# A change to a kernel

A Trainium2 kernel in raw Bass. Each change is traced through the code before it is run; then its result is given, and at the end why.

## The inputs

The reference program's inputs, by name, type and shape:

~~~text
x: float32 [2, 512, 1024]
ctx_4096: float32 [2, 1024, 1024]
L0_attn_attn_qkvw: float32 [1024, 3072]
L0_attn_attn_qkvb: float32 [3072]
L0_attn_attn_ow: float32 [1024, 1024]
L0_attn_attn_ob: float32 [1024]
L0_xattn_x1_scale: float32 [1]
L0_xattn_x1_zp: float32 [1]
L0_xattn_x2_scale: float32 [1]
L0_xattn_x2_zp: float32 [1]
L0_ffn_W_base: float32 [1024, 1024]
L0_ffn_b_base: float32 [1024]
L0_ffn_W_router: float32 [8, 1024]
L0_ffn_A: float32 [8, 16, 1024]
L0_ffn_B: float32 [8, 1024, 16]
~~~

## The kernel

This version passes the check below. Parts that the changes do not touch are left out, as marked.

~~~python
import concourse.bass as bass
from concourse import mybir
from concourse.alu_op_type import AluOpType as ALU
from contextlib import ExitStack
def decoder_layer(nc, xT, x, wqkv, qkvb, ow, ob, ctx_in, scales, wbT, bb, art, bt, out):
    f32, f32r, bf16, u32 = mybir.dt.float32, mybir.dt.float32r, mybir.dt.bfloat16, mybir.dt.uint32
    ACT = mybir.ActivationFunctionType
    AX = mybir.AxisListType.X
    P = 128
    H = x.shape[1]
    TOK = x.shape[0]
    NB = ctx_in.shape[0]
    S = TOK // NB
    KT = H // P
    HD = 32
    HPG = P // HD
    G = H // P
    QT = S // P
    NS = HPG * QT
    UNITS = G * NB
    SM_SCALE = float(HD) ** -0.5
    NE = 8
    ER = art.shape[2] - NE
    R = ER // NE
    SCALING = 32.0 / R
    EPS = 1e-5
    QMAX = 255.0
    MAGIC = 1.5 * 2.0 ** 23
    PACK_HI2, PACK_LO, SHIFT = HD, 2 * HD, 3 * HD
    NT = TOK // P
    PACK_INC = 6 * 16
    es = ExitStack()
    with es:
        KB = 1024
        base = 16512
        def at(name, off, shape, dt):
            return nc.alloc_sbuf_tensor_at(name, shape, dt, offset=base + int(off * KB))
# ... lines 38 to 40 left out
        w_hi = at("w_hi", 64, [P, 3, KT, P], f32r)
        w_lo = at("w_lo", 76, [P, 3, KT, P], f32r)
        w_raw = at("w_raw", 88, [P, 3, KT, P], f32)
# ... lines 44 to 50 left out
        v_nat = at("v_nat", 172, [P, 2, QT, P], f32)
        vT = at("vT", 176, [P, S], f32)
# ... lines 53 to 57 left out
        ident = at("ident", 190, [P, P], f32)
# ... lines 59 to 62 left out
        ob_sb = at("ob_sb", 200, [P, H], f32)
# ... lines 64 to 99 left out
        banks = [es.enter_context(nc.psum_tensor(f"bank{i}", [P, 512], f32)) for i in range(8)]
        PROJ0, PROJ1, ST0, CTX = 0, 1, 4, 6
        MAX = (2, 3, 7)
        def rows_bank(s):
            return PROJ1 if isinstance(s, int) and s == UNITS else PROJ0
# ... lines 105 to 108 left out
        def context_bank(u):
            return PROJ0 if isinstance(u, int) and u == UNITS - 2 else CTX
        ctx_d = nc.dram_tensor("ctx_scratch", [H, TOK], f32).ap()
        c2_d = nc.dram_tensor("c2_scratch", [NB * KT, P, H], bf16).ap()
        x2_d = nc.dram_tensor("x2_scratch", [TOK, H], f32).ap()
        r_d = nc.dram_tensor("r_scratch", [NS, P], f32).ap()
# ... lines 115 to 126 left out
        sem = {n: es.enter_context(nc.semaphore(n)) for n in names}
        big_in = [[es.enter_context(nc.semaphore(f"big_in{b}_{k}")) for k in range(KT)] for b in range(NB)]
        c2_in = [es.enter_context(nc.semaphore(f"c2_in{b}")) for b in range(NB)]
        wq_in = [es.enter_context(nc.semaphore(f"wq_in{half}")) for half in range(2)]
        w_first = [es.enter_context(nc.semaphore(f"w_first{n}")) for n in (1, 2)]
        by_parity = {n: [es.enter_context(nc.semaphore(f"{n}_{q}")) for q in range(2)]
                     for n in ("a_in", "xr_in", "x2_in", "x2_out", "o_out")}
        packed = [es.enter_context(nc.semaphore(f"packed{j}")) for j in range(HPG)]
# ... lines 135 to 145 left out
        def stages(s):
            if not isinstance(s, int):
                return True, True, True
            return s < UNITS, 1 <= s <= UNITS, s >= 2
        def divides(s):
            return not isinstance(s, int) or s >= 3
        def score_slot(n):
            return 2 + (38 * n + 14) // 15
        def wait_alone(eng, semaphore, value):
            eng.wait_ge(semaphore, value)
            eng.sem_inc(sem["passed"], 1)
        def bank(i, lo=0, hi=512):
            return banks[i][:, lo:hi]
        @block.sync
        def _(sp):
            def load_x(b, k):
                sp.dma_start(big_raw[:, k, b * S:(b + 1) * S], xT[k * P:(k + 1) * P, b * S:(b + 1) * S]).then_inc(big_in[b][k], 16)
            wq_v = wqkv.rearrange("g p a k c -> g p (a k c)")
            for half in range(2):
                ks = slice(half * KT // 2, (half + 1) * KT // 2)
                sp.dma_start(w_raw[:, 0, ks], wqkv[0, :, 0, ks]).then_inc(wq_in[half], 16)
                if half == 0:
                    load_x(0, 0)
            for k in range(1, KT):
                load_x(0, k)
            sp.dma_start(bias[:, :, :], qkvb).then_inc(sem["bias_in"], 16)
            for n in (1, 2):
                sp.dma_start(w_raw[:, n], wqkv[0, :, n]).then_inc(w_first[n - 1], 16)
            for n in range(4):
                sp.dma_start(sc[:, n:n + 1], scales[n].rearrange("(a n) -> a n", a=1).to_broadcast([P, 1])).then_inc(sem["const_in"], 16)
            for k in range(KT):
                load_x(1, k)
            sp.dma_start(ob_sb[:, :], ob.rearrange("(a n) -> a n", a=1).to_broadcast([P, H])).then_inc(sem["const_w"], 16)
            def pack(s, par, j, which):
                rows = slice(j * HD, (j + 1) * HD)
                if which == "q":
                    parts = ((qp, 0, q_hi), (qp, PACK_HI2, q_lo), (qp, PACK_LO, q_hi))
                else:
                    parts = ((kp, 0, k_hi), (kp, PACK_HI2, k_hi), (kp, PACK_LO, k_lo))
                if not isinstance(s, int) or s >= 2:
                    sp.wait_ge(sem["st_mm"], NS * (s - 2) + QT * (j + 1))
                for dst, row, src in parts:
                    sp.dma_start(dst[row:row + HD, par, j, :].bitcast(f32), src[rows, :].bitcast(f32)).then_inc(packed[j], 16)
            def load_ow(h, projected):
                sp.wait_ge(sem["proj_done"], projected)
                for k in range(KT):
                    sp.dma_start(big_raw[:, k, h * S:(h + 1) * S], ow[k * P:(k + 1) * P, h * S:(h + 1) * S]).then_inc(big_in[h][k], 16)
            def load_c2(b):
                sp.wait_ge(sem["c2_out"], 16 * KT * (b + 1))
                sp.dma_start(c2[:, b], c2_d[b * KT:(b + 1) * KT].rearrange("k p n -> p k n")).then_inc(c2_in[b], 16)
            def store_context(u, q, gu):
                wait_alone(sp, sem["ctx_ok"], u + 1)
                sp.dma_start(ctx_d[bass.ds(gu * P, P), q * S:(q + 1) * S], ctxs[:, :]).then_inc(sem["ctx_out"], 16)
            def store_recip(u):
                wait_alone(sp, sem["r_row_ok"], u + 1)
                if not isinstance(u, int) or u >= 1:
                    wait_alone(sp, sem["r_in"], 16 * HPG * u)
                sp.dma_start(r_d, r_row[:, :]).then_inc(sem["r_out"], 16)
            def spread_recip(u):
# ... lines 205 to 207 left out
                for j in range(HPG):
                    sp.dma_start(r_all[j * HD:(j + 1) * HD, :], r_heads[j:j + 1, :].to_broadcast([HD, S])).then_inc(sem["r_in"], 16)
            def step(s, par, g):
                proj, maxima, finish = stages(s)
                if proj:
                    if not isinstance(s, int) or s >= 1:
                        wait_alone(sp, sem["ctxq_ok"], s)
                    sp.dma_start(c_raw[:, :], ctx_tiles[bass.ds(s, 1)].rearrange("a p n -> (a p) n")).then_inc(sem["ctxq_in"], 16)
                if proj and par == 0 and (not isinstance(s, int) or s < UNITS - 2):
                    if isinstance(s, int) and s == 0:
                        sp.wait_ge(sem["wq_lo"], 2)
                    wait_alone(sp, sem["w_split"], 3 * (g + 1) - 1)
                    sp.dma_start(w_raw[:].rearrange("p a k c -> p (a k c)"), wq_v[bass.ds(g + 1, 1)].rearrange("a p n -> (a p) n")).then_inc(sem["w_in"], 16)
                if isinstance(s, int) and s == UNITS - 1:
                    load_ow(0, 3 * s)
                if divides(s) and (not isinstance(s, int) or s < UNITS):
                    store_context(s - 3, 1 - par, g - 2 + par)
                if finish:
                    store_recip(s - 2)
                if proj:
                    wait_alone(sp, sem["lo_ok"], 2 * s + 1)
                    early = range(HPG if isinstance(s, int) and s < 2 else 2)
                    for j in early:
                        pack(s, par, j, "q")
                if finish:
                    spread_recip(s - 2)
                if proj:
                    wait_alone(sp, sem["lo_ok"], 2 * s + 2)
                    pack(s, par, 0, "k")
                    pack(s, par, 1, "k")
                    if 2 not in early:
                        pack(s, par, 2, "q")
                if maxima:
                    sp.wait_ge(sem["m_ok"], s)
                    for half in range(2):
                        sp.dma_start(qp[SHIFT + half:SHIFT + half + 1, 1 - par, :, :].rearrange("a j (t q) -> a (j t) q", q=P).bitcast(f32),
                                     m_row[:, half, :].bitcast(f32)).then_inc(sem["shift_in"], 16)
                if isinstance(s, int) and s == UNITS - 1:
                    sp.wait_ge(sem["proj_done"], 3 * UNITS)
                    load_c2(0)
                if proj:
                    pack(s, par, 2, "k")
                    if 3 not in early:
                        pack(s, par, 3, "q")
                    pack(s, par, 3, "k")
                if proj:
                    wait_alone(sp, sem["ctxq_ok"], s + 1)
                    sp.dma_start(c2_d[bass.ds(s, 1)].rearrange("a p n -> (a p) n"), c_q[:, :]).then_inc(sem["c2_out"], 16)
            step(0, 0, 0)
            step(1, 1, 0)
            step(2, 0, 1)
            step(3, 1, 1)
# ... lines 260 to 276 left out
            def load_first_tile(q):
                sp.dma_start(cx_raw[:, q, 0:KT - 1], ctx_v[:, 0:KT - 1, q * S:q * S + P]).then_inc(by_parity["a_in"][q], 16)
# ... lines 279 to 301 left out
            def load_wb(k):
                sp.dma_start(wb_raw[:, bass.ds(k, 1), :].rearrange("p a n -> p (a n)"), wbT[bass.ds(k * P, P), :]).then_inc(sem["wb_in"], 16)
# ... lines 304 to 354 left out
            for half, done in ((1, "o_second"), (0, "o_first")):
                cols = slice(half * 512, (half + 1) * 512)
                sp.wait_ge(sem[done], 1)
                sp.dma_start(out[(NB * S - P):NB * S, cols], r3[:, 1, cols]).then_inc(by_parity["o_out"][1], 16)
            for q in range(2):
                sp.wait_ge(by_parity["o_out"][q], 16 * NT // 2 + 16 * q)
        @block.tensor
        def _(pe):
            def split_mm(dst, lhs, rhs, k, last_k, first=None):
                for n, (a, b) in enumerate(((0, 0), (0, 1), (1, 0))):
                    mm = nc.tensor.matmul(dst, lhs[a], rhs[b], start=(k == 0 and n == 0) if first is None else False,
                                          stop=(k == last_k and n == 2))
                return mm
            def step(s, par, g):
                proj, maxima, finish = stages(s)
                first = isinstance(s, int) and s == 0
                cols = slice(par * S, (par + 1) * S)
                def transpose_v():
                    pe.wait_ge(sem["vT_ok"], s)
                    pe.wait_ge(sem["lo_ok"], 2 * s)
                    if not isinstance(s, int) or s >= 2:
                        pe.wait_ge(sem["m_ok"], s - 1)
                    if isinstance(s, int) and s == 1:
                        pe.wait_ge(sem["const_ok"], 1)
                    for t in range(QT):
                        mm = nc.tensor.transpose(bank(PROJ0, t * P, (t + 1) * P), vT[:, t * P:(t + 1) * P], ident[:, :])
                    mm.then_inc(sem["vt_mm"], 1)
                def project(n):
                    piece, k = n // KT, n % KT
                    dst = bank(PROJ1 if piece != 1 else PROJ0)
                    if first and piece == 0 and k in (0, KT // 2):
                        pe.wait_ge(sem["wq_lo"], 1 + 2 * k // KT)
                    elif k == 0:
                        pe.wait_ge(sem["w_split"], 3 * g + piece)
                        if piece == 0 and not first:
                            pe.wait_ge(sem["vT_ok"], s)
                        if piece == 1 and not first:
                            pe.wait_ge(sem["v_ok"], s)
                        if piece == 2:
                            pe.wait_ge(sem["lo_ok"], 2 * s + 1)
                    if isinstance(s, int) and s < NB and piece == 0:
                        pe.wait_ge(sem["x_lo_ok"], s * KT + k + 1)
                    mm = split_mm(dst, (w_hi[:, piece, k, :], w_lo[:, piece, k, :]),
                                  (big_hi[:, k, cols], big_lo[:, k, cols]), k, KT - 1)
                    if k == KT - 1:
                        mm.then_inc(sem["proj_done"], 1)
                def score(n):
                    j, t = n // QT, n % QT
                    if t == 0:
                        pe.wait_ge(packed[j], PACK_INC * s)
                    if n >= 3:
                        pe.wait_ge(sem["sum_ok"], NS * (s - 1) + n - 2)
                    elif n == 0 and (not isinstance(s, int) or s >= 2):
                        pe.wait_ge(sem["sum_ok"], NS * (s - 1))
                    nc.tensor.matmul(bank(MAX[n % 3]), qp[0:SHIFT, 1 - par, j, t * P:(t + 1) * P],
                                     kp[0:SHIFT, 1 - par, j, :], start=True, stop=True).then_inc(sem["max_mm"], 1)
                def maxima_to_rows():
                    pe.wait_ge(sem["rowmax"], NS * s)
                    if proj:
                        pe.wait_ge(sem["lo_ok"], 2 * s + 2)
                    nc.tensor.transpose(banks[rows_bank(s)][0:NS, 0:P], m_col[:, :], ident[:, :]).then_inc(sem["m_mm"], 1)
                def recip_to_rows():
                    pe.wait_ge(sem["r_ok"], s - 1)
                    if divides(s):
                        pe.wait_ge(sem["ctx_ok"], s - 2)
                    nc.tensor.transpose(banks[recip_bank(s)][0:NS, P:2 * P], r_col[:, :], ident[:, :]).then_inc(sem["r_mm"], 1)
                def score_t(n):
                    j, t = n // QT, n % QT
                    if n == 0:
                        pe.wait_ge(sem["shift_in"], 32 * (s - 1))
                        if isinstance(s, int) and s == 2:
                            pe.wait_ge(sem["plus_ok"], 1)
                    if n >= 2:
                        pe.wait_ge(sem["exp_ok"], NS * (s - 2) + n - 1)
                    nc.tensor.matmul(bank(ST0 + n % 2), kp[0:SHIFT + 2, par, j, t * P:(t + 1) * P],
                                     qp[0:SHIFT + 2, par, j, :], start=True, stop=True).then_inc(sem["st_mm"], 1)
                def context():
                    pe.wait_ge(sem["v_ok"], s - 1)
                    pe.wait_ge(sem["r_row_ok"], s - 1)
                    if isinstance(s, int) and s == UNITS:
                        pe.wait_ge(sem["v_ok"], s)
                    elif divides(s):
                        pe.wait_ge(sem["ctx_ok"], s - 2)
                    for t in range(QT):
                        pe.wait_ge(sem["exp_ok"], NS * (s - 1) - QT + t + 1)
                        for j in range(HPG):
                            mm = nc.tensor.matmul(banks[context_bank(s - 2)][j * HD:(j + 1) * HD, :], v_nat[:, par, t, j * HD:(j + 1) * HD],
                                                  probs[:, j, t, :], start=(t == 0), stop=(t == QT - 1), skip_group_check=True)
                    mm.then_inc(sem["pv_mm"], 1)
                def last_steps():
                    sums = 0
                    for n in range(NS):
                        if maxima:
                            score(n)
                        if n == 2:
                            recip_to_rows()
                        score_t(n)
                        if not maxima:
                            until = (n + 1) * 8 // 5 if n < 10 else 2 * KT + (n - 9) * 2 * KT // 6
                            while sums < until:
                                if sums == 0:
                                    pe.wait_ge(sem["sum_ok"], NS * UNITS)
                                if sums % (2 * KT) == 0:
                                    pe.wait_ge(c2_in[sums // (2 * KT)], 16)
                                if sums == 2 * KT:
                                    pe.wait_ge(sem["ctx_ok"], UNITS - 1)
                                column_sums(sums // (2 * KT), sums % (2 * KT))
                                sums += 1
                    if maxima:
                        maxima_to_rows()
                    context()
                if maxima:
                    transpose_v()
                if not proj:
                    last_steps()
                    return
                done = 0
                for q in range(3 * NS):
                    if proj and q % 2 == 0:
                        project(q // 2)
                    if maxima and done < NS and q == score_slot(done):
                        score(done)
                        done += 1
                    if maxima and q == 3 * NS - 3:
# ... lines 479 to 485 left out
            def column_sums(b, n):
# ... lines 487 to 489 left out
                if n == 2 * KT - 1:
                    mm.then_inc(sem["cs_mm"], 1)
            steps_of(pe, step)
            def out_project(n, par, h):
                if h == 0:
# ... lines 495 to 497 left out
                    else:
                        pe.wait_ge(sem["corr_ok"], NB)
                elif not isinstance(n, int) or n >= 1:
                    pe.wait_ge(sem["r1_ok"], n)
# ... lines 502 to 584 left out
            def experts(n, par, halves=(0, 1)):
# ... lines 586 to 588 left out
                for h in halves:
                    cols = slice(h * 512, (h + 1) * 512)
                    mm = split_mm(bank(2 * par + h), (hwT_hi[:, :], hwT_lo[:, :]), (bt_hi[:, cols], bt_lo[:, cols]), 0, 0, first=False)
                mm.then_inc(sem["c_mm" if h else "c_half"], 1)
            def last_step(n, par, i, more):
                hidden(n)
                base(n, par, 0)
                if more:
                    transpose_x2(n + 1, 1 - par, i + par)
                transpose_hw(n)
                if isinstance(n, int) and n == 0:
                    transpose_c1(NT - 1)
                base(n, par, 1, more)
                experts(n, par, (0, 1) if more else (1,))
                if isinstance(n, int) and n == 0:
                    context_product(NT - 1, 1)
# ... lines 605 to 613 left out
        def _(act):
            def split_x(b, ks):
                cols = slice(b * S, (b + 1) * S)
                for k in ks:
                    act.wait_ge(big_in[b][k], 16)
                    nc.scalar.activation(big_hi[:, k, cols], big_raw[:, k, cols], ACT.Identity).then_inc(sem["x_hi_ok"], 1)
            split_x(0, range(KT))
            act.wait_ge(sem["scale_q"], 1)
            def round_ow(h, k):
                cols = slice(h * S, (h + 1) * S)
                act.wait_ge(big_in[h][k], 32)
                nc.scalar.activation(big_hi[:, k, cols], big_raw[:, k, cols], ACT.Identity).then_inc(sem["ow_hi"], 1)
            def step(s, par, g):
                proj, maxima, finish = stages(s)
                prev = not isinstance(s, int) or s >= 1
                def exp_scores(i):
                    j, t = i // QT, i % QT
                    act.wait_ge(sem["st_mm"], NS * (s - 2) + i + 1)
                    if i == 0 and (not isinstance(s, int) or s >= 3):
                        act.wait_ge(sem["pv_mm"], s - 2)
                    nc.scalar.activation(probs[:, j, t, :], bank(ST0 + i % 2), ACT.Exp).then_inc(sem["exp_ok"], 1)
                def exp_sum(n):
                    act.wait_ge(sem["rowmax"], NS * (s - 1) + n + 1)
                    nc.scalar.activation(bank(MAX[n % 3]), bank(MAX[n % 3]), ACT.Exp, bias=m_col[:, n:n + 1],
                                         accum_out=l_col[:, 1 - par, n:n + 1]).then_inc(sem["sum_ok"], 1)
                done = 0
                for q in range(3, 3 * NS + 3):
                    if finish and q % 3 == 0:
                        exp_scores(q // 3 - 1)
                    if maxima and done < NS and q == (score_slot(done) + 3 if proj else 3 * done + 3):
                        exp_sum(done)
                        done += 1
                    if isinstance(s, int) and s == 0 and q in (16, 33):
                        split_x(1, range(5) if q == 16 else range(5, KT))
                    if isinstance(s, int) and s == UNITS - 1 and q % 3 == 0 and q // 3 > NS - KT:
                        round_ow(0, q // 3 - 1 - (NS - KT))
                    if isinstance(s, int) and s == UNITS + 1 and q == 21:
                        split_first_tile(0)
                    if isinstance(s, int) and s == UNITS + 1 and q == 39:
                        split_last_group(0)
                if proj:
                    act.wait_ge(sem["proj_done"], 3 * s + 3)
                    if prev:
                        wait_alone(act, sem["vt_mm"], s)
                    nc.scalar.activation(vT[:, :], bank(PROJ1), ACT.Identity,
                                         bias=bias[:, bass.ds(g, 1), 2:3].rearrange("p a b -> p (a b)")).then_inc(sem["vT_ok"], 1)
            step(0, 0, 0)
            step(1, 1, 0)
# ... lines 662 to 669 left out
            def split_first_tile(q):
                act.wait_ge(sem["st_mm"], NS * (UNITS - 1 + q))
                act.wait_ge(by_parity["a_in"][q], 16)
                nc.scalar.activation(cx_hi[q][:, 0:KT - 1].rearrange("p k c -> p (k c)"),
                                     cx_raw[:, q, 0:KT - 1].rearrange("p k c -> p (k c)"), ACT.Identity).then_inc(sem["cx_hi_ok"], 1)
            def split_last_group(q):
                act.wait_ge(sem["cx7_in"], 16 * (q + 1))
                nc.scalar.activation(cx_hi[q][:, KT - 1, :], cx_raw[:, q, KT - 1, :], ACT.Identity).then_inc(sem["cx7_hi"], 1)
            step(UNITS + 1, 1, G)
            def split_cx(n, par, i):
                act.wait_ge(by_parity["a_in"][par], 16 * (i + 1))
                if not isinstance(n, int) or n >= 2:
                    act.wait_ge(sem["a_mm"], n - 1)
                nc.scalar.activation(cx_hi[par][:].rearrange("p k c -> p (k c)"), cx_raw[:, par].rearrange("p k c -> p (k c)"), ACT.Identity).then_inc(sem["cx_hi_ok"], 1)
            def copy_c1T(m, q):
                act.wait_ge(sem["tr_mm"], m + 1)
# ... lines 686 to 753 left out
            def last_step(n, par, more):
                if not isinstance(n, int) or n >= 2:
                    exp_logits(n)
                if more:
                    copy_x2T(n + 1, 1 - par)
                if isinstance(n, int) and n == 0:
                    copy_c1T(NT - 1, 1)
                    scale_product(NT - 1, 1)
                    exp_logits(1)
                    normalise(1, qtmp[:, 1, :], x1s[:, 1, :], "nm2", "x2_ok", NT - 1)
                act.wait_ge(sem["nm3"], n + 1)
                if not more:
                    nc.scalar.activation(r3[:, par, 0:512], r3[:, par, 0:512], ACT.Identity, scale=mv[:, 0, 2:3], bias=mv[:, 0, 3:4]).then_inc(sem["o_first"], 1)
                    return
                nc.scalar.activation(r3[:, par, :], r3[:, par, :], ACT.Identity, scale=mv[:, 0, 2:3], bias=mv[:, 0, 3:4]).then_inc(sem["o_ok"], 1)
            last_step(0, 0, True)
            last_step(1, 1, True)
# ... lines 771 to 776 left out
        def _(pool):
            def split_w(g_next, piece, done):
                if done is None:
                    pool.wait_ge(w_first[piece - 1], 16)
                else:
                    pool.wait_ge(sem["w_in"], 16 * g_next)
                if done is not None:
                    wait_alone(pool, sem["proj_done"], done)
                if piece == 0:
                    nc.gpsimd.tensor_scalar(w_raw[:, 0], w_raw[:, 0], SM_SCALE, 0.0, ALU.mult, ALU.add).then_inc(sem["w_scaled"], 1)
                    wait_alone(pool, sem["w_scaled"], g_next)
                nc.gpsimd.tensor_scalar(w_hi[:, piece], w_raw[:, piece], 1.0, 0.0, ALU.mult, ALU.add).then_inc(sem["w_hi_ok"], 1)
                pool.wait_ge(sem["w_hi_ok"], 3 * g_next + piece)
                nc.gpsimd.tensor_tensor(w_lo[:, piece], w_raw[:, piece], w_hi[:, piece].bitcast(f32), ALU.subtract).then_inc(sem["w_split"], 1)
            nc.gpsimd.memset(ident[:, :], 0.0).then_inc(sem["idb_ok"], 1)
            nc.gpsimd.memset(onesb[:, :], 1.0).then_inc(sem["idb_ok"], 1)
            nc.gpsimd.memset(consts[:, 0:1], -0.5).then_inc(sem["idb_ok"], 1)
            nc.gpsimd.iota(iota[:, :], [[1, NE]], channel_multiplier=0, allow_small_or_imprecise_dtypes=True).then_inc(sem["idb_ok"], 1)
            pool.wait_ge(sem["idb_ok"], 4)
            nc.gpsimd.affine_select(out=ident[:, :], in_=ident[:, :], compare_op=ALU.not_equal, fill=1.0,
                                    base=0, pattern=[[-1, P]], channel_multiplier=1).then_inc(sem["idb_ok"], 1)
            pool.wait_ge(sem["idb_ok"], 5)
            nc.gpsimd.tensor_copy(identb[:, :], ident[:, :]).then_inc(sem["const_ok"], 1)
            split_w(0, 1, None)
            split_w(0, 2, None)
            def step(s, par, g):
                proj, maxima, finish = stages(s)
                split = proj and par == 1 and (not isinstance(s, int) or s < UNITS - 1)
                if proj:
                    wait_alone(pool, sem["ctxq_in"], 16 * (s + 1))
                    if isinstance(s, int) and s == 0:
                        pool.wait_ge(sem["sc_ok"], 3)
                    nc.gpsimd.tensor_scalar(c_raw[:, :], c_raw[:, :], sc[:, 6:7], sc[:, 3:4], ALU.mult, ALU.add).then_inc(sem["ctxq_1"], 1)
                if split:
                    split_w(g + 1, 0, 3 * s + 1)
                    split_w(g + 1, 1, 3 * s + 2)
                    split_w(g + 1, 2, 3 * s + 3)
            steps_of(pool, step)
            def residual(par, i):
                pool.wait_ge(by_parity["xr_in"][par], 16 * (i + 1))
                nc.gpsimd.tensor_tensor(xres[:, par, :], xres[:, par, :], ob_sb[:, :], ALU.add).then_inc(sem["xr_ok"], 1)
            def rstd(ve, ok, n, row):
                pool.wait_ge(sem[ve], n)
                nc.gpsimd.tensor_tensor(mv[:, row, 2:3], mv[:, row, 1:2], consts[:, 0:1], ALU.pow).then_inc(sem[ok], 1)
            def split_wb(h, k):
                cols = slice(h * 512, (h + 1) * 512)
                pool.wait_ge(sem["wb_hi"], h * KT + k + 1)
                nc.gpsimd.tensor_tensor(big_lo[:, k, cols], wb_raw[:, k, cols], big_hi[:, k, cols].bitcast(f32), ALU.subtract).then_inc(sem["wb_lo_odd"], 1)
            def tail_step(n, par, i):
                more = not isinstance(n, int) or n < NT
# ... lines 827 to 829 left out
                        pool.wait_ge(sem["const_w"], 16)
# ... lines 831 to 859 left out
            def last_step(n, par, i):
                pool.wait_ge(by_parity["x2_in"][par], 16 * (i + 1))
                if not isinstance(n, int) or n >= 2:
                    pool.wait_ge(sem["r3_ok"], n - 1)
                nc.gpsimd.tensor_tensor(xb[:, par, :], x2s[:, par, :], bb_sb[:, :], ALU.add).then_inc(sem["xb_ok"], 1)
                if isinstance(n, int) and n == 0:
                    tail_step(NT, 0, NT // 2)
                rstd("ve3", "rstd3", n + 1, 0)
            pool.wait_ge(sem["bt_in"], 32)
            last_step(0, 0, 0)
            last_step(1, 1, 0)
            with pool.Fori(1, NT // 2) as i:
                last_step(2 * i, 0, i)
                last_step(2 * i + 1, 1, i)
        @block.vector
        def _(dve):
            def split_wq(half):
                ks = slice(half * KT // 2, (half + 1) * KT // 2)
                dve.wait_ge(wq_in[half], 16)
                nc.vector.tensor_scalar(w_hi[:, 0, ks], w_raw[:, 0, ks], SM_SCALE, None, ALU.mult).then_inc(sem["wq_hi"], 1)
                dve.wait_ge(sem["wq_hi"], half + 1)
                nc.vector.scalar_tensor_tensor(w_lo[:, 0, ks], w_raw[:, 0, ks], SM_SCALE, w_hi[:, 0, ks].bitcast(f32),
                                               ALU.mult, ALU.subtract).then_inc(sem["wq_lo"], 1)
            def split_x(b, ks):
                cols = slice(b * S, (b + 1) * S)
                for k in ks:
                    if b == 0 and k in (0, 2):
                        split_wq(k // 2)
                    dve.wait_ge(sem["x_hi_ok"], b * KT + k + 1)
                    nc.vector.tensor_tensor(big_lo[:, k, cols], big_raw[:, k, cols], big_hi[:, k, cols].bitcast(f32), ALU.subtract).then_inc(sem["x_lo_ok"], 1)
            split_x(0, range(KT))
            dve.wait_ge(sem["bias_in"], 16)
            nc.vector.tensor_scalar(bias[:, :, 0], bias[:, :, 0], SM_SCALE, None, ALU.mult).then_inc(sem["scale_q"], 1)
            dve.wait_ge(sem["scale_q"], 1)
            def quant_constants():
# ... lines 895 to 900 left out
                dve.wait_ge(sem["sc_ok"], 1)
                nc.vector.tensor_scalar(sc[:, 7:9], sc[:, 7:9], MAGIC, -MAGIC, ALU.add, ALU.add).then_inc(sem["sc_ok"], 1)
                dve.wait_ge(sem["sc_ok"], 2)
                nc.vector.tensor_tensor(sc[:, 9:10], sc[:, 7:8], sc[:, 1:2], ALU.subtract)
                nc.vector.tensor_tensor(sc[:, 10:11], sc[:, 8:9], sc[:, 3:4], ALU.subtract).then_inc(sem["sc_ok"], 1)
                dve.wait_ge(sem["sc_ok"], 3)
                for n in range(2):
# ... lines 908 to 910 left out
            def split_ow(h, k):
                cols = slice(h * S, (h + 1) * S)
                dve.wait_ge(sem["ow_hi"], h * KT + k + 1)
                nc.vector.tensor_tensor(big_lo[:, k, cols], big_raw[:, k, cols], big_hi[:, k, cols].bitcast(f32), ALU.subtract).then_inc(sem["ow_lo"], 1)
            def divide(u):
                dve.wait_ge(sem["r_in"], 16 * HPG * (u + 1))
                dve.wait_ge(sem["pv_mm"], u + 1)
                if not isinstance(u, int) or u >= 1:
                    dve.wait_ge(sem["ctx_out"], 16 * u)
                nc.vector.tensor_tensor(ctxs[:, :], bank(context_bank(u)), r_all[:, :], ALU.mult).then_inc(sem["ctx_ok"], 1)
# ... lines 921 to 925 left out
            def copy_recip(u):
                dve.wait_ge(sem["r_mm"], u + 1)
                if not isinstance(u, int) or u >= 1:
                    dve.wait_ge(sem["r_out"], 16 * u)
                nc.vector.tensor_copy(r_row[:, :], banks[recip_bank(u + 2)][0:NS, P:2 * P]).then_inc(sem["r_row_ok"], 1)
            def step(s, par, g):
                proj, maxima, finish = stages(s)
                begin = isinstance(s, int) and s == 0
                def low(piece):
                    hi, lo = ((q_hi, q_lo), (k_hi, k_lo))[piece]
                    wait_alone(dve, sem["proj_done"], 3 * s + piece + 1)
                    if not isinstance(s, int) or s >= 1:
                        for h in range(HPG):
                            wait_alone(dve, packed[h], PACK_INC * s)
                    nc.vector.tensor_scalar(hi[:, :], bank(PROJ1 if piece == 0 else PROJ0),
                                            bias[:, bass.ds(g, 1), piece:piece + 1].rearrange("p a b -> p (a b)"), None, ALU.add).then_inc(sem["hi_ok"], 1)
                    wait_alone(dve, sem["hi_ok"], 2 * s + piece + 1)
                    nc.vector.scalar_tensor_tensor(lo[:, :], bank(PROJ1 if piece == 0 else PROJ0),
                                                   bias[:, bass.ds(g, 1), piece:piece + 1].rearrange("p a b -> p (a b)"),
                                                   hi[:, :].bitcast(f32), ALU.add, ALU.subtract).then_inc(sem["lo_ok"], 1)
                def clip_context():
                    dve.wait_ge(sem["ctxq_1"], s + 1)
                    if not isinstance(s, int) or s >= 1:
                        dve.wait_ge(sem["c2_out"], 16 * s)
                    nc.vector.tensor_scalar(c_raw[:, :], c_raw[:, :], 0.0, QMAX, ALU.max, ALU.min).then_inc(sem["ctxq_2"], 1)
                def round_context():
                    dve.wait_ge(sem["ctxq_2"], s + 1)
                    nc.vector.tensor_scalar(c_q[:, :], c_raw[:, :], MAGIC, consts[:, 2:3], ALU.add, ALU.subtract).then_inc(sem["ctxq_ok"], 1)
                if maxima:
                    dve.wait_ge(sem["vt_mm"], s)
                    if not isinstance(s, int) or s >= 3:
                        dve.wait_ge(sem["pv_mm"], s - 2)
                    nc.vector.tensor_copy(v_nat[:, 1 - par].rearrange("p t c -> p (t c)"), bank(PROJ0)).then_inc(sem["v_ok"], 1)
                if divides(s):
                    divide(s - 3)
                if finish:
                    invert_sums(s - 2, par)
                for n in range(NS):
                    if maxima:
                        dve.wait_ge(sem["max_mm"], NS * (s - 1) + n + 1)
                        if n == 0 and (not isinstance(s, int) or s >= 2):
                            dve.wait_ge(sem["m_mm"], s - 1)
                        nc.vector.reduce_max(m_col[:, n:n + 1], bank(MAX[n % 3]), AX, negate=True).then_inc(sem["rowmax"], 1)
                    if finish and n == 2:
                        copy_recip(s - 2)
                    if proj and n in (5, 11):
                        low(0 if n == 5 else 1)
                    if proj and n == 8 and not begin:
                        clip_context()
                    if begin and n in (5, 11):
                        split_x(1, range(4) if n == 5 else range(4, KT))
                    if proj and n == 13 and not begin:
                        round_context()
                if begin:
                    quant_constants()
                    clip_context()
                    round_context()
                    nc.vector.memset(kp[SHIFT:SHIFT + 2, :, :, :].bitcast(f32), 1.0).then_inc(sem["plus_ok"], 1)
                if maxima:
                    dve.wait_ge(sem["m_mm"], s)
                    if not isinstance(s, int) or s >= 2:
                        dve.wait_ge(sem["shift_in"], 32 * (s - 1))
                    nc.vector.tensor_copy(m_row[:, 0, :], banks[rows_bank(s)][0:NS, 0:P]).then_inc(sem["m_hi_ok"], 1)
                    dve.wait_ge(sem["m_hi_ok"], s)
                    nc.vector.tensor_tensor(m_row[:, 1, :], banks[rows_bank(s)][0:NS, 0:P], m_row[:, 0, :].bitcast(f32), ALU.subtract).then_inc(sem["m_ok"], 1)
            step(0, 0, 0)
            step(1, 1, 0)
# ... lines 993 to 1205 left out
def kernel(x, ctx_4096, L0_attn_attn_qkvw, L0_attn_attn_qkvb, L0_attn_attn_ow, L0_attn_attn_ob,
# ... lines 1207 to 1211 left out
    P = 128
    B, S, H = x.shape
    G = H // P
# ... lines 1215 to 1228 left out
    E, R, _ = L0_ffn_A.shape
# ... lines 1230 to 1233 left out
    aps = [nc.dram_tensor(f"in_{n}", a.shape, mybir.dt.from_np(a.dtype), kind="ExternalInput").ap() for n, a in arrays.items()]
    out = nc.dram_tensor("out", (B * S, H), mybir.dt.float32, kind="ExternalOutput").ap()
# ... lines 1236 to 1239 left out
~~~

## The check

Each version is built for the chip and then run in the instruction-level simulator with its race detector on. The run must end, and the outputs must be finite and agree with the reference within bounds. A version can fail by a data race, a semaphore race, a deadlock, NaN or inf, wrong values, a read of memory that it has not written, or a refusal by the build. The simulator fills memory that was never written with NaN and refuses most reads of bytes that still belong to an earlier tile.

## Change 1, to the kernel above

~~~diff
--- before.py
+++ after.py
@@ -29,6 +29,7 @@
     PACK_HI2, PACK_LO, SHIFT = HD, 2 * HD, 3 * HD
     NT = TOK // P
     PACK_INC = 6 * 16
+    FIRST = KT - 1
     es = ExitStack()
     with es:
         KB = 1024
@@ -127,8 +128,7 @@
         sem = {n: es.enter_context(nc.semaphore(n)) for n in names}
         big_in = [[es.enter_context(nc.semaphore(f"big_in{b}_{k}")) for k in range(KT)] for b in range(NB)]
         c2_in = [es.enter_context(nc.semaphore(f"c2_in{b}")) for b in range(NB)]
-        wq_in = [es.enter_context(nc.semaphore(f"wq_in{half}")) for half in range(2)]
-        w_first = [es.enter_context(nc.semaphore(f"w_first{n}")) for n in (1, 2)]
+        wv_in = es.enter_context(nc.semaphore("wv_in"))
         by_parity = {n: [es.enter_context(nc.semaphore(f"{n}_{q}")) for q in range(2)]
                      for n in ("a_in", "xr_in", "x2_in", "x2_out", "o_out")}
         packed = [es.enter_context(nc.semaphore(f"packed{j}")) for j in range(HPG)]
@@ -149,8 +149,8 @@
             return s < UNITS, 1 <= s <= UNITS, s >= 2
         def divides(s):
             return not isinstance(s, int) or s >= 3
-        def score_slot(n):
-            return 2 + (38 * n + 14) // 15
+        def score_slot(n, second):
+            return 8 + (32 * n + 14) // 15 if second else 2 + (38 * n + 14) // 15
         def wait_alone(eng, semaphore, value):
             eng.wait_ge(semaphore, value)
             eng.sem_inc(sem["passed"], 1)
@@ -161,21 +161,15 @@
             def load_x(b, k):
                 sp.dma_start(big_raw[:, k, b * S:(b + 1) * S], xT[k * P:(k + 1) * P, b * S:(b + 1) * S]).then_inc(big_in[b][k], 16)
             wq_v = wqkv.rearrange("g p a k c -> g p (a k c)")
-            for half in range(2):
-                ks = slice(half * KT // 2, (half + 1) * KT // 2)
-                sp.dma_start(w_raw[:, 0, ks], wqkv[0, :, 0, ks]).then_inc(wq_in[half], 16)
-                if half == 0:
-                    load_x(0, 0)
-            for k in range(1, KT):
+            for k in range(KT):
+                sp.dma_start(w_raw[:, 0:2, k], wqkv[0, :, 0:2, k]).then_inc(big_in[0][k], 16)
                 load_x(0, k)
             sp.dma_start(bias[:, :, :], qkvb).then_inc(sem["bias_in"], 16)
-            for n in (1, 2):
-                sp.dma_start(w_raw[:, n], wqkv[0, :, n]).then_inc(w_first[n - 1], 16)
+            sp.dma_start(w_raw[:, 2], wqkv[0, :, 2]).then_inc(wv_in, 16)
+            for k in range(KT):
+                load_x(1, k)
             for n in range(4):
                 sp.dma_start(sc[:, n:n + 1], scales[n].rearrange("(a n) -> a n", a=1).to_broadcast([P, 1])).then_inc(sem["const_in"], 16)
-            for k in range(KT):
-                load_x(1, k)
-            sp.dma_start(ob_sb[:, :], ob.rearrange("(a n) -> a n", a=1).to_broadcast([P, H])).then_inc(sem["const_w"], 16)
             def pack(s, par, j, which):
                 rows = slice(j * HD, (j + 1) * HD)
                 if which == "q":
@@ -215,8 +209,8 @@
                     sp.dma_start(c_raw[:, :], ctx_tiles[bass.ds(s, 1)].rearrange("a p n -> (a p) n")).then_inc(sem["ctxq_in"], 16)
                 if proj and par == 0 and (not isinstance(s, int) or s < UNITS - 2):
                     if isinstance(s, int) and s == 0:
-                        sp.wait_ge(sem["wq_lo"], 2)
-                    wait_alone(sp, sem["w_split"], 3 * (g + 1) - 1)
+                        sp.wait_ge(sem["wq_lo"], KT)
+                    wait_alone(sp, sem["w_split"], 3 * (g + 1) - 1 + FIRST)
                     sp.dma_start(w_raw[:].rearrange("p a k c -> p (a k c)"), wq_v[bass.ds(g + 1, 1)].rearrange("a p n -> (a p) n")).then_inc(sem["w_in"], 16)
                 if isinstance(s, int) and s == UNITS - 1:
                     load_ow(0, 3 * s)
@@ -226,7 +220,8 @@
                     store_recip(s - 2)
                 if proj:
                     wait_alone(sp, sem["lo_ok"], 2 * s + 1)
-                    early = range(HPG if isinstance(s, int) and s < 2 else 2)
+                    begin = isinstance(s, int) and s == 0
+                    early = range(1 if begin else HPG if isinstance(s, int) and s < 2 else 2)
                     for j in early:
                         pack(s, par, j, "q")
                 if finish:
@@ -234,6 +229,8 @@
                 if proj:
                     wait_alone(sp, sem["lo_ok"], 2 * s + 2)
                     pack(s, par, 0, "k")
+                    if begin:
+                        pack(s, par, 1, "q")
                     pack(s, par, 1, "k")
                     if 2 not in early:
                         pack(s, par, 2, "q")
@@ -253,6 +250,8 @@
                 if proj:
                     wait_alone(sp, sem["ctxq_ok"], s + 1)
                     sp.dma_start(c2_d[bass.ds(s, 1)].rearrange("a p n -> (a p) n"), c_q[:, :]).then_inc(sem["c2_out"], 16)
+                if isinstance(s, int) and s == 1:
+                    sp.dma_start(ob_sb[:, :], ob.rearrange("(a n) -> a n", a=1).to_broadcast([P, H])).then_inc(sem["const_w"], 16)
             step(0, 0, 0)
             step(1, 1, 0)
             step(2, 0, 1)
@@ -368,6 +367,7 @@
             def step(s, par, g):
                 proj, maxima, finish = stages(s)
                 first = isinstance(s, int) and s == 0
+                second = isinstance(s, int) and s == 1
                 cols = slice(par * S, (par + 1) * S)
                 def transpose_v():
                     pe.wait_ge(sem["vT_ok"], s)
@@ -377,23 +377,34 @@
                     if isinstance(s, int) and s == 1:
                         pe.wait_ge(sem["const_ok"], 1)
                     for t in range(QT):
-                        mm = nc.tensor.transpose(bank(PROJ0, t * P, (t + 1) * P), vT[:, t * P:(t + 1) * P], ident[:, :])
+                        mm = nc.tensor.transpose(bank(ST0 + 1 if second else PROJ0, t * P, (t + 1) * P), vT[:, t * P:(t + 1) * P], ident[:, :])
                     mm.then_inc(sem["vt_mm"], 1)
                 def project(n):
                     piece, k = n // KT, n % KT
-                    dst = bank(PROJ1 if piece != 1 else PROJ0)
-                    if first and piece == 0 and k in (0, KT // 2):
-                        pe.wait_ge(sem["wq_lo"], 1 + 2 * k // KT)
+                    dst = bank(ST0 if first and piece == 2 else PROJ1 if piece != 1 else PROJ0)
+                    if first:
+                        if piece == 0:
+                            pe.wait_ge(sem["x_lo_ok"], k + 1)
+                            pe.wait_ge(sem["wq_lo"], k + 1)
+                        elif piece == 1:
+                            pe.wait_ge(sem["w_split"], k + 1)
+                        elif k == 0:
+                            pe.wait_ge(sem["w_split"], FIRST + 2)
                     elif k == 0:
-                        pe.wait_ge(sem["w_split"], 3 * g + piece)
-                        if piece == 0 and not first:
-                            pe.wait_ge(sem["vT_ok"], s)
-                        if piece == 1 and not first:
+                        pe.wait_ge(sem["w_split"], 3 * g + piece + FIRST)
+                        if piece == 0:
+                            if second:
+                                pe.wait_ge(sem["lo_ok"], 1)
+                            else:
+                                pe.wait_ge(sem["vT_ok"], s)
+                        if piece == 1 and second:
+                            pe.wait_ge(sem["lo_ok"], 2)
+                        elif piece == 1:
                             pe.wait_ge(sem["v_ok"], s)
                         if piece == 2:
                             pe.wait_ge(sem["lo_ok"], 2 * s + 1)
-                    if isinstance(s, int) and s < NB and piece == 0:
-                        pe.wait_ge(sem["x_lo_ok"], s * KT + k + 1)
+                    if second and piece == 0:
+                        pe.wait_ge(sem["x_lo_ok"], KT + k + 1)
                     mm = split_mm(dst, (w_hi[:, piece, k, :], w_lo[:, piece, k, :]),
                                   (big_hi[:, k, cols], big_lo[:, k, cols]), k, KT - 1)
                     if k == KT - 1:
@@ -424,6 +435,7 @@
                         pe.wait_ge(sem["shift_in"], 32 * (s - 1))
                         if isinstance(s, int) and s == 2:
                             pe.wait_ge(sem["plus_ok"], 1)
+                            pe.wait_ge(sem["v_ok"], 1)
                     if n >= 2:
                         pe.wait_ge(sem["exp_ok"], NS * (s - 2) + n - 1)
                     nc.tensor.matmul(bank(ST0 + n % 2), kp[0:SHIFT + 2, par, j, t * P:(t + 1) * P],
@@ -463,16 +475,25 @@
                     if maxima:
                         maxima_to_rows()
                     context()
-                if maxima:
+                if maxima and not second:
                     transpose_v()
                 if not proj:
                     last_steps()
                     return
+                if first:
+                    for k in range(KT):
+                        project(k)
+                        project(KT + k)
+                    for k in range(KT):
+                        project(2 * KT + k)
+                    return
                 done = 0
                 for q in range(3 * NS):
+                    if second and q == 2 * KT:
+                        transpose_v()
                     if proj and q % 2 == 0:
                         project(q // 2)
-                    if maxima and done < NS and q == score_slot(done):
+                    if maxima and done < NS and q == score_slot(done, second):
                         score(done)
                         done += 1
                     if maxima and q == 3 * NS - 3:
@@ -615,13 +636,13 @@
             def split_x(b, ks):
                 cols = slice(b * S, (b + 1) * S)
                 for k in ks:
-                    act.wait_ge(big_in[b][k], 16)
+                    act.wait_ge(big_in[b][k], 32 - 16 * b)
                     nc.scalar.activation(big_hi[:, k, cols], big_raw[:, k, cols], ACT.Identity).then_inc(sem["x_hi_ok"], 1)
             split_x(0, range(KT))
             act.wait_ge(sem["scale_q"], 1)
             def round_ow(h, k):
                 cols = slice(h * S, (h + 1) * S)
-                act.wait_ge(big_in[h][k], 32)
+                act.wait_ge(big_in[h][k], 48 - 16 * h)
                 nc.scalar.activation(big_hi[:, k, cols], big_raw[:, k, cols], ACT.Identity).then_inc(sem["ow_hi"], 1)
             def step(s, par, g):
                 proj, maxima, finish = stages(s)
@@ -640,7 +661,7 @@
                 for q in range(3, 3 * NS + 3):
                     if finish and q % 3 == 0:
                         exp_scores(q // 3 - 1)
-                    if maxima and done < NS and q == (score_slot(done) + 3 if proj else 3 * done + 3):
+                    if maxima and done < NS and q == (score_slot(done, isinstance(s, int) and s == 1) + 3 if proj else 3 * done + 3):
                         exp_sum(done)
                         done += 1
                     if isinstance(s, int) and s == 0 and q in (16, 33):
@@ -655,7 +676,7 @@
                     act.wait_ge(sem["proj_done"], 3 * s + 3)
                     if prev:
                         wait_alone(act, sem["vt_mm"], s)
-                    nc.scalar.activation(vT[:, :], bank(PROJ1), ACT.Identity,
+                    nc.scalar.activation(vT[:, :], bank(PROJ1 if prev else ST0), ACT.Identity,
                                          bias=bias[:, bass.ds(g, 1), 2:3].rearrange("p a b -> p (a b)")).then_inc(sem["vT_ok"], 1)
             step(0, 0, 0)
             step(1, 1, 0)
@@ -777,7 +798,7 @@
         def _(pool):
             def split_w(g_next, piece, done):
                 if done is None:
-                    pool.wait_ge(w_first[piece - 1], 16)
+                    pool.wait_ge(wv_in, 16)
                 else:
                     pool.wait_ge(sem["w_in"], 16 * g_next)
                 if done is not None:
@@ -786,8 +807,13 @@
                     nc.gpsimd.tensor_scalar(w_raw[:, 0], w_raw[:, 0], SM_SCALE, 0.0, ALU.mult, ALU.add).then_inc(sem["w_scaled"], 1)
                     wait_alone(pool, sem["w_scaled"], g_next)
                 nc.gpsimd.tensor_scalar(w_hi[:, piece], w_raw[:, piece], 1.0, 0.0, ALU.mult, ALU.add).then_inc(sem["w_hi_ok"], 1)
-                pool.wait_ge(sem["w_hi_ok"], 3 * g_next + piece)
+                pool.wait_ge(sem["w_hi_ok"], 3 * g_next + piece + FIRST)
                 nc.gpsimd.tensor_tensor(w_lo[:, piece], w_raw[:, piece], w_hi[:, piece].bitcast(f32), ALU.subtract).then_inc(sem["w_split"], 1)
+            def split_first_wk(k):
+                pool.wait_ge(big_in[0][k], 32)
+                nc.gpsimd.tensor_scalar(w_hi[:, 1, k], w_raw[:, 1, k], 1.0, 0.0, ALU.mult, ALU.add).then_inc(sem["w_hi_ok"], 1)
+                pool.wait_ge(sem["w_hi_ok"], k + 1)
+                nc.gpsimd.tensor_tensor(w_lo[:, 1, k], w_raw[:, 1, k], w_hi[:, 1, k].bitcast(f32), ALU.subtract).then_inc(sem["w_split"], 1)
             nc.gpsimd.memset(ident[:, :], 0.0).then_inc(sem["idb_ok"], 1)
             nc.gpsimd.memset(onesb[:, :], 1.0).then_inc(sem["idb_ok"], 1)
             nc.gpsimd.memset(consts[:, 0:1], -0.5).then_inc(sem["idb_ok"], 1)
@@ -797,7 +823,8 @@
                                     base=0, pattern=[[-1, P]], channel_multiplier=1).then_inc(sem["idb_ok"], 1)
             pool.wait_ge(sem["idb_ok"], 5)
             nc.gpsimd.tensor_copy(identb[:, :], ident[:, :]).then_inc(sem["const_ok"], 1)
-            split_w(0, 1, None)
+            for k in range(KT):
+                split_first_wk(k)
             split_w(0, 2, None)
             def step(s, par, g):
                 proj, maxima, finish = stages(s)
@@ -873,18 +900,17 @@
                 last_step(2 * i + 1, 1, i)
         @block.vector
         def _(dve):
-            def split_wq(half):
-                ks = slice(half * KT // 2, (half + 1) * KT // 2)
-                dve.wait_ge(wq_in[half], 16)
-                nc.vector.tensor_scalar(w_hi[:, 0, ks], w_raw[:, 0, ks], SM_SCALE, None, ALU.mult).then_inc(sem["wq_hi"], 1)
-                dve.wait_ge(sem["wq_hi"], half + 1)
-                nc.vector.scalar_tensor_tensor(w_lo[:, 0, ks], w_raw[:, 0, ks], SM_SCALE, w_hi[:, 0, ks].bitcast(f32),
+            def split_wq(k):
+                dve.wait_ge(big_in[0][k], 32)
+                nc.vector.tensor_scalar(w_hi[:, 0, k], w_raw[:, 0, k], SM_SCALE, None, ALU.mult).then_inc(sem["wq_hi"], 1)
+                dve.wait_ge(sem["wq_hi"], k + 1)
+                nc.vector.scalar_tensor_tensor(w_lo[:, 0, k], w_raw[:, 0, k], SM_SCALE, w_hi[:, 0, k].bitcast(f32),
                                                ALU.mult, ALU.subtract).then_inc(sem["wq_lo"], 1)
             def split_x(b, ks):
                 cols = slice(b * S, (b + 1) * S)
                 for k in ks:
-                    if b == 0 and k in (0, 2):
-                        split_wq(k // 2)
+                    if b == 0:
+                        split_wq(k)
                     dve.wait_ge(sem["x_hi_ok"], b * KT + k + 1)
                     nc.vector.tensor_tensor(big_lo[:, k, cols], big_raw[:, k, cols], big_hi[:, k, cols].bitcast(f32), ALU.subtract).then_inc(sem["x_lo_ok"], 1)
             split_x(0, range(KT))
@@ -951,11 +977,14 @@
                 def round_context():
                     dve.wait_ge(sem["ctxq_2"], s + 1)
                     nc.vector.tensor_scalar(c_q[:, :], c_raw[:, :], MAGIC, consts[:, 2:3], ALU.add, ALU.subtract).then_inc(sem["ctxq_ok"], 1)
-                if maxima:
+                second = isinstance(s, int) and s == 1
+                def copy_v():
                     dve.wait_ge(sem["vt_mm"], s)
                     if not isinstance(s, int) or s >= 3:
                         dve.wait_ge(sem["pv_mm"], s - 2)
-                    nc.vector.tensor_copy(v_nat[:, 1 - par].rearrange("p t c -> p (t c)"), bank(PROJ0)).then_inc(sem["v_ok"], 1)
+                    nc.vector.tensor_copy(v_nat[:, 1 - par].rearrange("p t c -> p (t c)"), bank(ST0 + 1 if second else PROJ0)).then_inc(sem["v_ok"], 1)
+                if maxima and not second:
+                    copy_v()
                 if divides(s):
                     divide(s - 3)
                 if finish:
@@ -966,14 +995,18 @@
                         if n == 0 and (not isinstance(s, int) or s >= 2):
                             dve.wait_ge(sem["m_mm"], s - 1)
                         nc.vector.reduce_max(m_col[:, n:n + 1], bank(MAX[n % 3]), AX, negate=True).then_inc(sem["rowmax"], 1)
+                    if second and n == 4:
+                        copy_v()
                     if finish and n == 2:
                         copy_recip(s - 2)
+                    if begin and n == 5:
+                        split_x(1, range(5))
                     if proj and n in (5, 11):
                         low(0 if n == 5 else 1)
                     if proj and n == 8 and not begin:
                         clip_context()
-                    if begin and n in (5, 11):
-                        split_x(1, range(4) if n == 5 else range(4, KT))
+                    if begin and n == 11:
+                        split_x(1, range(5, KT))
                     if proj and n == 13 and not begin:
                         round_context()
                 if begin:
~~~

### Trace

1. The diff, in order.
 - `FIRST = KT - 1`. `wq_in` and `w_first` (4 semaphores) become one `wv_in`.
 - `score_slot` gains `second`, giving a later table for step 1.
 - SP start: per k, `w_raw[:, 0:2, k]` and x both count on `big_in[0][k]`. V weights count on `wv_in`. The scales follow `load_x(1, k)`.
 - SP step: `wq_lo` waits for KT, `w_split` gains FIRST, step 0 packs in another order, and `ob_sb` loads at the end of step 1.
 - PE: step 0 interleaves Q and K and puts V in bank 4 (ST0). Step 1 transposes V into bank 5 at q = 16. Waits on `lo_ok`, `w_split` and `v_ok` change.
 - ACT: thresholds 32/16 and 48/32, and the vT source bank.
 - Pool: `split_first_wk` per k. DVE: `split_wq` per k, `copy_v` at n = 4 in step 1, and new places for the `split_x(1, ...)` calls.

2. Sizes. `out_project` halves of 512 and the PSUM width suggest H = 1024 and S = 512, so KT = 8, QT = 4, NS = 16, UNITS = 16, FIRST = 7. `w_raw` is 3*8*128*4 = 12288 bytes, which matches offsets 76 and 88.

3. `big_in[0][k]`: do two DMAs on one semaphore let a wait pass early? Each adds 16, and ACT, DVE and Pool all wait for 32, the sum of both full counts. The Trainium skill's DMA page warns that shared counts mislead at intermediate values; 32 is reachable only when both have landed. The next increment is `load_ow(0, 3*s)`, behind `proj_done` 45, hence behind PE's uses of `w_split`, `wq_lo` and `x_lo_ok`, and so behind all three waiters. `round_ow` then needs 32+16 = 48 for h = 0 and 16+16 = 32 for h = 1; the formula `48 - 16 * h` gives both.

4. Pool counts. `split_first_wk(k)` brings `w_hi_ok` to k+1 and `w_split` to k+1, ending at 8. `split_w(0, 2, None)` waits `w_hi_ok` 0+2+7 = 9, reached by its own producer, then `w_split` = 9. For g = 1, piece 0 gives 3+0+7 = 10, and piece 2 gives 12. PE in step 0: piece 1 waits k+1, piece 2 waits 9. Step 2 (g = 1) waits 10, 11, 12. The SP reload waits 3-1+7 = 9 plus `wq_lo` 8, so every reader of all three pieces of `w_raw` has ended. Middle trip g = 4: piece 1 waits 20; production is 8+1+3*3+2 = 20. Last g = 7: piece 2 waits 23+... = 21+2+7 = 30, and production is 9+21 = 30.

5. PE step 0. `project(k)` waits `x_lo_ok` k+1 and `wq_lo` k+1; DVE makes `split_wq(k)` and then x_lo for each k, and `x_lo_ok` carries ACT's x_hi. `project(8+k)` waits Pool. Q accumulates in bank 1 and K in bank 0, so the two open groups cannot clear each other's bits. `proj_done` becomes 1 at project(7), 2 at project(15), 3 at project(23). DVE `low(0)` reads bank 1 while PE may write bank 0 then bank 4; `low(1)` reads bank 0 while PE writes bank 4. No bank is shared.

6. Who orders bank 4? ACT reads it after `proj_done` 3 and raises `vT_ok` 1. PE's next write there is `score_t(0)` in step 2, and PE has passed `vT_ok` 1 in step 1's `transpose_v`. That read-before-write is ordered.

7. Bank 5. PE transposes at q = 16 after `vT_ok` 1, `lo_ok` 2 and `const_ok` 1. DVE `copy_v` waits `vt_mm` 1. PE's next write is `score_t(1)` in step 2, after the added `v_ok` 1 wait at n = 0. `v_nat[0]` is read by `context` after `v_ok` 1. ACT's second write of vT still waits `vt_mm` 1.

8. PROJ banks in step 1. Piece 0 rewrites bank 1 after `lo_ok` 1, whose producer was its last reader in step 0. Piece 1 rewrites bank 0 after `lo_ok` 2; the old `v_ok` wait guarded a bank-0 transpose that is now in bank 5. Piece 2 takes bank 1 after `lo_ok` 3. `maxima_to_rows` takes bank 0 after `lo_ok` 4. Step 2 is back on `vT_ok` 2, `m_ok` 1 and `v_ok` 2.

9. Can step 1 deadlock? Slots: n = 0 at 8, 1 at 11, 2 at 13, 3 at 15, 4 at 8+142//15 = 17, 5 at 19, 11 at 32, 15 at 8+494//15 = 40. All are distinct and below 45. ACT's slots+3 end at 43, inside its range to 50. DVE's `copy_v` follows reduce_max(4), which needs score(4) at q = 17, after the transpose at 16. That transpose needs only step-0 results. `low(0)` at n = 5 needs `proj_done` 4 (q = 14), and project(16) at q = 32 needs `lo_ok` 3 from it. `low(1)` follows score(11) at q = 32 and needs `proj_done` 5 from q = 30. Score(3) at 15 needs exp_sum(0), for which only score(0) is needed. No cycle.

10. Step 0 on the others. DVE now does `split_x(1, range(5))` before `low(0)`. ACT makes those five x_hi at q = 16 after `scale_q`, which DVE raised before step 0; the loads were issued before SP's first wait. ACT's remaining 5..7 at q = 33 need no PE result, and DVE takes them after `low(1)`. PE's wait `x_lo_ok` 8+k+1 counts 16 at the end.

11. SP packing in step 0: q0, k0, q1, k1, q2, then k2, q3, k3. Each head gets 6 DMAs, 96 = PACK_INC. For s = 1 all q are early; for s >= 2 the old order holds. All step-0 packs are issued before SP waits `ctxq_ok` 1, so `low(0)` of step 1 can get `packed` 96. The scales load before step 0, so `quant_constants` (its body is partly left out) has its source.

12. `ob_sb` has the same bytes and `const_w` count, only later; the printed Pool wait for 16 still guards it. Any other reader would be in left-out lines. The region was already reserved for it from the start. A tail reader comes long after the load is issued at step 1, so no cycle.

13. Operands: `w_raw[:, 0:2, k]` is partition by 2 by 128, contiguous in the last dimension and split by a leading 128. Per-k slices `[:, 0, k]` are plain 2-D for both engines, and Pool touches only SBUF. Other callers of `score_slot` in left-out lines cannot be seen; both printed ones pass two arguments.

14. Weighing. No fault followed from a step. The riskiest new access is V passing through bank 5, later a score bank; the added `pe.wait_ge(sem["v_ok"], 1)` closes it, with `vT_ok` closing bank 4. The forecast is that the version passes.

Verdict before the run: it passes the check (chance of passing: 90 in 100).

### Result

The version passed the check. It also gave the right result on a Trainium2 chip.

## Why change 1 passed

A near version deadlocked:

~~~text
DeadlockException: Deadlock detected!
simulate(): machine quiescent with 27 timeline(s) still parked — deadlock:
  core 0 I-1122: parked on SemWait { wait: SyncWait { sync_type: semaphore, id: 123, ant_name: Some("sum_ok"), wait_mode: sem_ge_imm, wait_value: Some(1), wait_reg: None }, receive_overhead_ns: 29 }
  core 0 I-188: parked on SemWait { wait: SyncWait { sync_type: semaphore, id: 111, ant_name: Some("lo_ok"), wait_mode: sem_ge_imm, wait_value: Some(3), wait_reg: None }, receive_overhead_ns: 0 }
[cut]
~~~

From that version to this one (the hunks that bear on the fault; 2 others are left out):

~~~diff
--- before.py
+++ after.py
@@ -377,5 +378,5 @@
                         pe.wait_ge(sem["const_ok"], 1)
                     for t in range(QT):
-                        mm = nc.tensor.transpose(bank(PROJ0, t * P, (t + 1) * P), vT[:, t * P:(t + 1) * P], ident[:, :])
+                        mm = nc.tensor.transpose(bank(ST0 + 1 if second else PROJ0, t * P, (t + 1) * P), vT[:, t * P:(t + 1) * P], ident[:, :])
                     mm.then_inc(sem["vt_mm"], 1)
                 def project(n):
@@ -393,13 +394,15 @@
                         pe.wait_ge(sem["w_split"], 3 * g + piece + FIRST)
                         if piece == 0:
-                            if isinstance(s, int) and s == 1:
+                            if second:
                                 pe.wait_ge(sem["lo_ok"], 1)
                             else:
                                 pe.wait_ge(sem["vT_ok"], s)
-                        if piece == 1:
+                        if piece == 1 and second:
+                            pe.wait_ge(sem["lo_ok"], 2)
+                        elif piece == 1:
                             pe.wait_ge(sem["v_ok"], s)
                         if piece == 2:
                             pe.wait_ge(sem["lo_ok"], 2 * s + 1)
-                    if isinstance(s, int) and s == 1 and piece == 0:
+                    if second and piece == 0:
                         pe.wait_ge(sem["x_lo_ok"], KT + k + 1)
                     mm = split_mm(dst, (w_hi[:, piece, k, :], w_lo[:, piece, k, :]),
@@ -433,4 +436,5 @@
                         if isinstance(s, int) and s == 2:
                             pe.wait_ge(sem["plus_ok"], 1)
+                            pe.wait_ge(sem["v_ok"], 1)
                     if n >= 2:
                         pe.wait_ge(sem["exp_ok"], NS * (s - 2) + n - 1)
@@ -975,9 +978,12 @@
                     dve.wait_ge(sem["ctxq_2"], s + 1)
                     nc.vector.tensor_scalar(c_q[:, :], c_raw[:, :], MAGIC, consts[:, 2:3], ALU.add, ALU.subtract).then_inc(sem["ctxq_ok"], 1)
-                if maxima:
+                second = isinstance(s, int) and s == 1
+                def copy_v():
                     dve.wait_ge(sem["vt_mm"], s)
                     if not isinstance(s, int) or s >= 3:
                         dve.wait_ge(sem["pv_mm"], s - 2)
-                    nc.vector.tensor_copy(v_nat[:, 1 - par].rearrange("p t c -> p (t c)"), bank(PROJ0)).then_inc(sem["v_ok"], 1)
+                    nc.vector.tensor_copy(v_nat[:, 1 - par].rearrange("p t c -> p (t c)"), bank(ST0 + 1 if second else PROJ0)).then_inc(sem["v_ok"], 1)
+                if maxima and not second:
+                    copy_v()
                 if divides(s):
                     divide(s - 3)
@@ -990,4 +996,6 @@
                             dve.wait_ge(sem["m_mm"], s - 1)
                         nc.vector.reduce_max(m_col[:, n:n + 1], bank(MAX[n % 3]), AX, negate=True).then_inc(sem["rowmax"], 1)
+                    if second and n == 4:
+                        copy_v()
                     if finish and n == 2:
                         copy_recip(s - 2)
~~~

The riskiest place is step 1, where V is transposed late. PE issues `transpose_v()` at q = 16, but `score(3)` sits at q = 15 and waits `sum_ok` 16*0+3-2 = 1. That count needs `exp_sum(0)`, hence `rowmax` 1, hence DVE's first `reduce_max`.

In the near version DVE ran the V copy under `if maxima:`, ahead of all its maxima, waiting `vt_mm` 1. PE waited for DVE and DVE for PE. The message prints `sum_ok` 1, likely PE at `score(3)`, and `lo_ok` 3, likely SP's `wait_alone(sp, sem["lo_ok"], 2 * s + 1)`, a bystander. The DVE entry is not among the printed ones.

Here `if second and n == 4: copy_v()` lets maxima 0 to 4 pass first; `score(4)` is at q = 17, after the transpose. That alone would not do with V in PROJ0: `project(8)` at q = 16 would wait `v_ok` 1, which needs `score(4)` at q = 17 (not run). So V goes to `ST0 + 1`, piece 1 waits `lo_ok` 2, and `pe.wait_ge(sem["v_ok"], 1)` guards that bank before `score_t`.

The deciding rule comes from the code: each queue meets its waits in program order, and no wait may need something placed behind it in a cycle.

The trace in hindsight. The forecast was right. Step 9 decided it: it placed `score(3)` at 15, the transpose at 16 and `score(4)` at 17, and put `copy_v` behind `reduce_max(4)`. Steps 7 and 8 covered the bank move that makes this order possible. Step 2 took S = 512 as a guess; KT = 8 follows from offsets 76 and 88. Steps 11, 12 and 13 touched left-out lines (`quant_constants`, any other readers of `ob_sb`, any other callers of `score_slot`); the pass leaves no failure there in this run. Step 14 named the bank-5 guard as riskiest, while the near run shows the DVE order at step 1 was the place that broke.

To carry over. When a producer is moved later inside one engine's loop, find its consumer's wait on the other engine and check that no earlier item of the producer's loop needs work queued behind that wait. If the consumer moves too, check the bank it reads against the next writer.
